# A change to a kernel

A Trainium2 kernel in raw Bass. Each change is traced through the code before it is run; then its result is given, and at the end why.

## The inputs

From the reference program:

~~~python
kernel_name = 'mk_xattn_ffn_d1_seqx_r4_b8bc81'
~~~

The reference program's inputs, by name, type and shape:

~~~text
x: float32 [8, 112, 1024]
ctx_4096: float32 [8, 375, 1024]
L0_xattn_Wq: float32 [1024, 4096]
L0_xattn_Wk: float32 [1024, 512]
L0_xattn_Wv: float32 [1024, 512]
L0_xattn_Wo: float32 [4096, 1024]
L0_ffn_gate_w: float32 [1024, 8]
L0_ffn_up_w: float32 [1024, 2048]
L0_ffn_down_w: float32 [2048, 1024]
L0_ffn_fc1_w: float32 [1024, 512]
L0_ffn_fc2_w: float32 [512, 1024]
L0_ffn_expert_w: float32 [512, 512]
L0_ffn_ln_gamma: float32 [1024]
L0_ffn_ln_beta: float32 [1024]
~~~

## The kernel

This version passes the check below. Parts that the changes do not touch are left out, as marked.

~~~python
from contextlib import ExitStack
import concourse.bass as bass
from concourse import mybir
F32 = mybir.dt.float32
F32R = mybir.dt.float32r
ALU = mybir.AluOpType
ACT = mybir.ActivationFunctionType
AX = mybir.AxisListType
P = 128
B, SQ, HID = 8, 112, 1024
SC = 375
NH, NKV, D = 32, 4, 128
G = NH // NKV
INT, LAT, NE = 2048, 512, 8
KEYS = SC + SQ
KP = 488
KT = KP // 4
ROWS = B * SQ
RT = ROWS // P
PARTS = ((0, 4 * P), (4 * P, ROWS))
NK = HID // P
QC = G * SQ
QT = QC // P
QH = QC // 2
SLAB = NK * P
SCALE = float(D) ** -0.5
XT_STORED = 16 * NK * 4
FREE = 16
EPS = 1e-5
T_Q = 0
T_WO = T_Q + NH
T_FC1 = T_WO + NKV * NK
T_EXP = T_FC1 + LAT // P
T_FC2 = T_EXP + LAT // P // 2
T_FFN = T_FC2 + HID // P // 2
N_SLABS = T_FFN + 4 * NK
EDGE = 4
SLAB_AT = (2 * list(range(EDGE)) + list(range(EDGE, NH - EDGE)) + 2 * list(range(NH - EDGE, NH))
# ... lines 39 to 41 left out
P_Q3 = P_Q2 + NH - 2 * EDGE
P_WO = P_Q3 + 2 * EDGE
P_SEG2 = P_WO + (NKV - 1) * NK
P_FC1 = P_SEG2 + 2 * NK
P_EXP = P_FC1 + 2 * (LAT // P)
P_FC2 = P_EXP + LAT // P // 2
P_FFN = P_FC2 + HID // P // 2
P_SEG3 = P_FFN + 3 * NK
N_POS = P_SEG3 + 2 * NK
assert N_POS == len(SLAB_AT)
def both(what, r):
    return [(what, r, 0), (what, r, 1)]
def weave(products, between):
    return [g for j, p in enumerate(products) for g in [p] + between.get(j, [])]
# ... lines 56 to 74 left out
C_Q2 = C_SEG1 + len(SEG1)
C_Q3 = C_Q2 + 2 * (NH - 2 * EDGE)
C_KV = C_Q3 + len(SEG_Q3)
C_WO = C_KV + 8 * B
C_SEG2 = C_WO + (NKV - 1) * 2 * NK
C_FFN = C_SEG2 + len(SEG2)
C_SEG3 = C_FFN + 3 * 2 * NK
WITH_HI = ("ln", "q", "n", "fc1", "exp")
def hi_before(segment, start):
    out = [start]
    for g in segment:
        out.append(out[-1] + (g[0] in WITH_HI))
    return out
# ... lines 88 to 90 left out
H_KV = H_Q3[-1]
H_SEG2 = hi_before(SEG2, H_KV + 8 * B)
H_FFN = H_SEG2[-1]
L_FFN = 2 * (LAT // P)
def xattn_ffn(nc, x, ctxT, slabs, wkv, gate, gamma, beta, out):
    with ExitStack() as top:
        def sb(name, cols, dt=F32):
            return top.enter_context(nc.sbuf_tensor(name, [P, cols], dt))
        def sem(name):
            return top.enter_context(nc.semaphore(name))
        def sems(name, n):
            return [sem(f"{name}{j}") for j in range(n)]
        def dram(name, shape):
            return nc.dram_tensor(name, shape, F32).ap()
# ... lines 105 to 111 left out
        RA = sb("act_region", 2 * 2 * NK * KP, F32R)
        RB = sb("mid_region", 16384, F32R)
        RC = sb("slab_split", 4 * SLAB, F32R)
        RD = sb("small_region", 2048, F32R)
        RAW = sb("slab_raw", 2 * SLAB)
        FB = sb("tile_region", 4096)
        YR = sb("y_region", NK * ROWS)
# ... lines 119 to 122 left out
        def part(t, at, n):
            return t[:, at:at + n]
        def rows_hl(region, tiles):
            views, at_ = [], 0
            for first, end in PARTS:
                n = tiles * (end - first)
                views.append([part(region, at_ + l * n, n).rearrange("p (k n) -> p k n", k=tiles) for l in range(2)])
                at_ += 2 * n
            return views
        XT = rows_hl(RA, NK)
        AT = [part(RA, l * NK * ROWS, NK * ROWS).rearrange("p (g n) -> p g n", g=G) for l in range(2)]
        HT = [[part(RA, (2 * j + l) * NK * KP, NK * KP).rearrange("p (k n) -> p k n", k=NK)
               for l in range(2)] for j in range(2)]
        IN = rows_hl(RA, NK)
        PIECE = 2 * 512
        WKV = [[part(RB, (2 * j + l) * PIECE, PIECE) for l in range(2)] for j in range(8)]
        at = 0
        QB = [part(RB, at + s * 2 * QC, 2 * QC) for s in range(2)]
        at += 4 * QC
        KB = [part(RB, at + s * 2 * KP, 2 * KP) for s in range(2)]
        at += 4 * KP
        VB = [part(RB, at + s * 8 * D, 8 * D) for s in range(2)]
        assert at + 16 * D <= 8 * PIECE
        PT = [part(RB, 8 * PIECE + l * 4 * QC, 4 * QC).rearrange("p (t n) -> p t n", t=4) for l in range(2)]
        X2 = rows_hl(RB, NK)
        WS = [[part(RC, (2 * s + l) * SLAB, SLAB) for l in range(2)] for s in range(2)]
        KVST = [[part(RD, (2 * s + l) * 512, 512) for l in range(2)] for s in range(2)]
        QSTV = [part(RD, s * 1024, 1024).rearrange("p (l n) -> p l n", l=2) for s in range(2)]
        KVSTV = QSTV
        GT = [part(RD, l * NK * P, NK * P).rearrange("p (k n) -> p k n", k=NK) for l in range(2)]
        RAWS = [part(RAW, s * SLAB, SLAB) for s in range(2)]
        PRAW = [part(FB, (j % 3) * PIECE, PIECE) for j in range(8)]
        CRAW = part(FB, 0, NK * SC).rearrange("p (k n) -> p k n", k=NK)
        PR = [part(FB, i * KP, KP) for i in range(QT)]
        XIN = [part(FB, s * HID, HID) for s in range(2)]
        XN = part(FB, 2 * HID, HID)
        BETA = part(FB, 3 * HID, HID)
        RWREP = part(FB, 0, ROWS).rearrange("p (r n) -> p r n", r=RT)
        RWB = part(FB, HID, ROWS)
        LGT = part(FB, 2 * HID, ROWS)
        RELU = part(FB, 3 * HID, 512)
        SQT = part(FB, 3 * HID + 512, 512)
        GAMMA = part(FB, 0, HID)
        XB = [part(FB, (1 + s) * HID, HID) for s in range(2)]
        CEN = part(FB, 3 * HID, HID)
        X7 = YR[:, :].rearrange("p (r n) -> p r n", r=RT)
        Y = YR[:, :].rearrange("p (k n) -> p k n", k=NK)
# ... lines 170 to 179 left out
        bank = [top.enter_context(nc.psum_tensor(f"bank{j}", [P, 512], F32)) for j in range(8)]
        GB = [bank[7], bank[3], bank[4], bank[5]]
        SB, AV = bank[0:3], bank[5:7]
        order = [GB[(C_WO + j) % 4] for j in range(4)]
        LAST_USE = [j for j in range(4) if order[j] is not bank[5]]
        TB = [order[j] for j in LAST_USE]
        LAST_USE.append([j for j in range(4) if order[j] is bank[5]][0])
        def gb(c):
            return GB[c % 4]
        s_x = sems("x_loaded", RT)
        s_raw = sems("slab_loaded", 2)
        s_piece = sems("kv_piece_loaded", 3)
        s_ctx = sem("ctx_loaded")
        s_lat = sems("latents_loaded", 2)
        s_xt = sem("xt_stored")
        s_qst = sems("q_stored", 2)
        s_kvst = sems("kv_stored", 2)
        s_qk = sems("qk_loaded", 2)
        s_v = sems("v_loaded", 2)
# ... lines 199 to 210 left out
        s_ev = sem("group_taken")
# ... lines 212 to 215 left out
        s_phi = sem("piece_hi")
        s_plo = sem("piece_lo")
# ... lines 218 to 225 left out
        s_t = sem("pT_done")
        s_pth = sem("pT_hi")
        s_ptl = sem("pT_lo")
        s_av = sem("av_done")
        s_avh = sem("av_hi")
        s_avl = sem("av_lo")
# ... lines 232 to 239 left out
        block = top.enter_context(nc.Block())
        def f32(ap):
            return ap.bitcast(F32)
        def row_tile(xt, l, r, h):
            return xt[r // 4][l][:, 4 * h:4 * h + 4, (r % 4) * P:(r % 4 + 1) * P]
        @block.sync
        def _(sp):
            def load_slab(p, s, slab):
                sp.wait_ge(s_wlo, p - 1)
                sp.dma_start(RAWS[s], slabs[slab]).then_inc(s_raw[s], 16)
            def next_slab(p):
                if p + 2 < N_POS:
                    load_slab(p + 2, p % 2, SLAB_AT[p + 2])
            def next_slabs(p0, n):
                assert SLAB_AT[p0 + 2:p0 + n + 2] == list(range(SLAB_AT[p0 + 2], SLAB_AT[p0 + 2] + n))
                with sp.Fori(0, n // 2) as i:
                    for s in range(2):
                        load_slab(p0 + 2 + 2 * i + s, s, SLAB_AT[p0 + 2] + 2 * i + s)
            def load_piece(j):
                if j >= 3:
                    sp.wait_ge(s_plo, j - 2)
                sp.dma_start(PRAW[j], wkv[j]).then_inc(s_piece[j % 3], 16)
            for r in range(RT):
                sp.dma_start(X7[:, r, :], x[r * P:(r + 1) * P, :]).then_inc(s_x[r], 16)
                if r in (3, 5):
                    s = (r - 3) // 2
                    sp.dma_start(RAWS[s], slabs[s]).then_inc(s_raw[s], 16)
            for j in range(3):
                load_piece(j)
            def store_q(kv, g, h, c, slot):
                sp.wait_ge(s_ev, c + 1)
                first, end = PARTS[h]
                sp.dma_start(q_d[kv, :, :, g, first:end],
                             f32(QSTV[slot][:, :, 0:end - first])).then_inc(s_qst[slot], 16)
            def store_q_of(segment, c0, p):
                for j, g in enumerate(segment):
                    if g[0] == "q" and g[1] == p:
                        store_q(g[2] // G, g[2] % G, g[3], c0 + j, g[1] % 2)
            pieces = {3: (3, 4), 4: (5, 6), 5: (7,)}
            for p in range(2 * EDGE):
                next_slab(p)
                for j in pieces.get(p, ()):
                    load_piece(j)
                store_q_of(SEG1, C_SEG1, p)
            sp.wait_ge(s_plo, 8)
            sp.dma_start(CRAW, ctxT[0]).then_inc(s_ctx, 16)
            def q_position(p, s, m_hi, m_lo, c):
                load_slab(p + 2, s, p + 2 - EDGE)
                for h in range(2):
                    store_q(m_hi, m_lo, h, c + h, h)
            def q_heads(kv, first, n):
                for g in range(first, first + n):
                    m = kv * G + g
                    q_position(m + EDGE, g % 2, kv, g, C_Q2 + 2 * (m - EDGE))
# ... lines 294 to 302 left out
            def latents(b, j):
                for l in range(2):
                    sp.dma_start(f32(HT[j][l][:, :, SC:KEYS]), xt_d[:, l, :, bass.ds(b * SQ, SQ)]).then_inc(s_lat[j], 16)
            for p in range(P_Q3, P_WO):
                next_slab(p)
                if p == P_Q3 + EDGE:
                    sp.wait_ge(s_mm, C_Q3 + EDGE)
                    sp.wait_ge(s_xt, XT_STORED)
                    latents(0, 0)
                store_q_of(SEG_Q3, C_Q3, p)
            def kv_batch(b, j, more):
                if more:
                    sp.wait_ge(s_mm, C_KV + 8 * b)
# ... lines 316 to 329 left out
            def load_qk(kv, b, n, s):
                for l in range(2):
                    sp.dma_start(f32(QB[s])[:, l * QC:(l + 1) * QC].rearrange("p (g c) -> p g c", g=G),
                                 q_d[kv, :, l, :, bass.ds(b * SQ, SQ)]).then_inc(s_qk[s], 16)
                sp.dma_start(f32(KB[s]), k_f[n]).then_inc(s_qk[s], 16)
            def load_v(n, s):
                sp.dma_start(f32(VB[s])[0:KT, :], v_f[n]).then_inc(s_v[s], 16)
# ... lines 337 to 350 left out
            def attention_loads(kv, b, n, s):
                sp.wait_ge(s_s, QT * n)
                load_qk(kv, b, n + 1, 1 - s)
                sp.wait_ge(s_av, 2 * n)
                load_v(n + 1, 1 - s)
            def loads_of_steps(kv, b0, n_steps):
                with sp.Fori(0, n_steps // 2) as i:
                    for j in range(2):
                        b = b0 + 2 * i + j
                        attention_loads(kv, b + 2, kv * B + b + 1, 1 - j)
# ... lines 361 to 415 left out
            def slab_lo(p, s):
                pool.wait_ge(s_whi, p + 1)
                pool.tensor_tensor(WS[s][1], RAWS[s], f32(WS[s][0]), ALU.subtract).then_inc(s_wlo, 1)
            def slabs_lo(p0, n):
                with pool.Fori(0, n // 2) as i:
                    for j in range(2):
                        slab_lo(p0 + 2 * i + j, 1 - j)
            def zero_pad(j):
                for l in range(2):
                    pool.memset(f32(HT[j][l][:, :, KEYS:KP]), 0.0).then_inc(s_pad, 1)
            def ctx_lo(b, j):
                pool.wait_ge(s_chi, b + 1)
                pool.tensor_tensor(HT[j][1][:, :, 0:SC], CRAW, f32(HT[j][0][:, :, 0:SC]),
                                   ALU.subtract).then_inc(s_clo, 1)
# ... lines 430 to 448 left out
            def p_normalise(n):
                for i in range(QT):
                    pool.wait_ge(s_rec, QT * n + i + 1)
                    pool.tensor_tensor(PR[i], PR[i], rrow[:, i:i + 1].broadcast_to([P, KP]),
                                       ALU.mult).then_inc(s_pn, 1)
# ... lines 454 to 476 left out
        def _(act):
            def slab_hi(p, s, c):
                act.wait_ge(s_raw[s], 8 * p + 16 - 8 * s)
                act.wait_ge(s_mm, c)
                act.activation(WS[s][0], RAWS[s], ACT.Copy).then_inc(s_whi, 1)
            def next_hi(p0, n, c0):
                with act.Fori(0, n // 2) as i:
                    for s in range(2):
                        slab_hi(p0 + 1 + 2 * i + s, 1 - s, c0 + 4 * i + 2 * s)
            def hi(c, dst, src, scale=1.0):
                act.wait_ge(s_mm, c + 1)
                act.activation(dst, src, ACT.Copy, scale=scale).then_inc(s_hi, 1)
            def sqrt_var(r, n):
                act.wait_ge(s_agg, n + 1)
                act.activation(sd[:, r:r + 1], mv[:, r, 1:2], ACT.Sqrt, bias=eps_ap).then_inc(s_sd, 1)
            def rows_hi(xt, r, h, c):
                hi(c, row_tile(xt, 0, r, h), gb(c)[:, :].rearrange("p (k n) -> p k n", k=4))
            def q_hi(c, c_static, h, slot, freed):
                act.wait_ge(s_qst[slot], FREE + freed)
                n = PARTS[h][1] - PARTS[h][0]
                hi(c, QSTV[slot][:, 0, 0:n], gb(c_static)[:, 0:n], SCALE)
            def split_piece(j):
                act.wait_ge(s_piece[j % 3], 16 * (j // 3 + 1))
                act.activation(WKV[j][0], PRAW[j], ACT.Copy).then_inc(s_phi, 1)
            eps_ap = small[:, 208:209]
            act.wait_ge(s_link, 1)
            seen = -1
            for r in range(2):
                sqrt_var(r, r)
            for j, g in enumerate(SEG1):
# ... lines 507 to 514 left out
                else:
                    _, p, m, h = g
                    slab_hi(p + 1, (p + 1) % 2, c)
                    q_hi(c, c, h, p % 2, 16 * (p // 2))
                    if h == 1:
                        split_piece(2 * m)
                        split_piece(2 * m + 1)
            def q_positions(i):
                for s in range(2):
                    c = C_Q2 + 4 * i + 2 * s
                    slab_hi(P_Q2 + 2 * i + s + 1, 1 - s, c)
                    for h in range(2):
                        q_hi(c + h, C_Q2 + 2 * s + h, h, h, 16 * EDGE + 32 * i + 16 * s)
            act.wait_ge(s_ev, C_Q2)
            with act.Fori(0, NK) as k:
                q_positions(k)
                for h, (first, end) in enumerate(PARTS):
                    for l in range(2):
                        act.dma_start(xt_d[:, l, k, first:end], f32(XT[h][l][:, k, :])).then_inc(s_xt, 16)
            with act.Fori(NK, (NH - 2 * EDGE) // 2) as i:
                q_positions(i)
            def ctx_hi(b, j, c):
                act.wait_ge(s_ctx, 16 * (b + 1))
                act.wait_ge(s_mm, c)
                act.activation(HT[j][0][:, :, 0:SC], CRAW, ACT.Copy).then_inc(s_chi, 1)
            for j, g in enumerate(SEG_Q3):
                _, p, m, h = g
# ... lines 542 to 547 left out
            def kv_hi(b, j, before, more):
                if more:
                    ctx_hi(b + 1, 1 - j, C_KV + 8 * b)
                for u in range(8):
                    s, c = u % 2, C_KV + u
                    p, n = (P, KP) if u < 4 else (KT, 512)
                    act.wait_ge(s_kvst[s], FREE + before + [0, 0, 16, 16, 32, 32, 64, 64][u])
                    hi(C_KV + 8 * b + u, KVST[s][0][0:p, 0:n], gb(c)[0:p, 0:n])
# ... lines 556 to 562 left out
            def exp(n, i):
                act.wait_ge(s_max, QT * n + i + 1)
                act.activation(PR[i][:, 0:KEYS], SB[i % 3][:, 0:KEYS], ACT.Exp, bias=negmax[:, i:i + 1],
                               accum_out=rowsum[:, i:i + 1]).then_inc(s_exp, 1)
            def attention(n, b, scores, av):
                for i in range(QT):
                    if av:
                        act.wait_ge(s_t, QT * (n - 1) + i + 1)
                        act.activation(PT[0][0:KT, :, i * P:(i + 1) * P],
                                       TB[i % 3][0:KT, :].rearrange("p (t n) -> p t n", t=4),
                                       ACT.Copy).then_inc(s_pth, 1)
                    if scores and i >= 1:
                        exp(n, i - 1)
                if scores:
                    exp(n, QT - 1)
                if av:
                    for a in range(2):
                        act.wait_ge(s_av, 2 * (n - 1) + a + 1)
                        act.activation(AT[0][:, 4 * a:4 * a + 4, bass.ds(b * SQ, SQ)],
                                       AV[a][:, 0:QH].rearrange("p (g n) -> p g n", g=4), ACT.Copy).then_inc(s_avh, 1)
            act.wait_ge(s_zero, 2)
            attention(0, 0, True, False)
            with act.Fori(0, NKV - 1) as kv:
                with act.Fori(0, B) as b:
                    attention(kv * B + b + 1, b, True, True)
                next_hi(P_WO + kv * NK, NK, C_WO + kv * 2 * NK)
            with act.Fori(0, B - 1) as b:
                attention((NKV - 1) * B + b + 1, b, True, True)
            attention(NKV * B, B - 1, False, True)
            act.wait_ge(s_misc, 32)
            act.wait_ge(s_gz, 1)
            act.activation(GT[0][:, :, 0:NE], gate_raw[:, :].rearrange("p (k e) -> p k e", k=NK),
                           ACT.Copy).then_inc(s_phi, 1)
            seen = -1
            for j, g in enumerate(SEG2):
# ... lines 598 to 612 left out
            def up(p0, c0):
                with act.Fori(0, NK // 2) as i:
                    for s in range(2):
                        m = 2 * i + s
                        slab_hi(p0 + 1 + m, 1 - s, c0 + 2 * m)
                        for h, (first, end) in enumerate(PARTS):
                            c, n = c0 + 2 * m + h, end - first
                            act.wait_ge(s_mm, c + 1)
                            act.activation(RELU[:, 0:n], gb(C_FFN + 2 * s + h)[:, 0:n], ACT.Relu).then_inc(s_relu, 1)
                            act.wait_ge(s_ev, c + 1)
                            act.activation(IN[h][0][:, m, :], SQT[:, 0:n], ACT.Copy).then_inc(s_hi, 1)
# ... lines 624 to 632 left out
        def _(dve):
            chain = [0]
            def link(ins):
                chain[0] += 1
                ins.then_inc(s_link, 1)
                dve.wait_ge(s_link, chain[0])
            def lo(c, h, dst, src, hi_of):
                dve.wait_ge(s_hi, h + 1)
                dve.tensor_tensor(dst, src, f32(hi_of), ALU.subtract).then_inc(s_ev, 1)
            def rows_lo(xt, r, h, c, nh):
                lo(c, nh, row_tile(xt, 1, r, h), gb(c)[:, :].rearrange("p (k n) -> p k n", k=4), row_tile(xt, 0, r, h))
            def mean_var(r, n, halves):
                for h in range(2):
                    ins = dve.bn_stats(stats[:, 6 * h:6 * h + 6], halves[h])
                link(ins)
                dve.bn_aggr(mv[:, r, :], stats).then_inc(s_agg, 1)
                dve.wait_ge(s_agg, n + 1)
            def reciprocal_sd(r, n):
                dve.wait_ge(s_sd, n + 1)
                link(dve.reciprocal(rs[:, r:r + 1], sd[:, r:r + 1]))
            def normalise(r, n, dst, src):
                reciprocal_sd(r, n)
                dve.tensor_scalar(dst, src, mv[:, r, 0:1], rs[:, r:r + 1], ALU.subtract, ALU.mult).then_inc(s_xn, 1)
            link(dve.memset(small[:, 208:209], EPS))
            def piece_lo(j):
                dve.wait_ge(s_phi, j + 1)
                dve.tensor_tensor(WKV[j][1], PRAW[j], f32(WKV[j][0]), ALU.subtract).then_inc(s_plo, 1)
            def q_lo(nh, c_static, h, slot):
                n = PARTS[h][1] - PARTS[h][0]
                dve.wait_ge(s_hi, nh + 1)
                dve.scalar_tensor_tensor(out=QSTV[slot][:, 1, 0:n], in0=gb(c_static)[:, 0:n], scalar=SCALE,
                                         in1=f32(QSTV[slot][:, 0, 0:n]), op0=ALU.mult, op1=ALU.subtract).then_inc(s_ev, 1)
            def x_stats(r):
                dve.wait_ge(s_x[r], 16)
                mean_var(r, r, [X7[:, r, 0:512], X7[:, r, 512:1024]])
# ... lines 668 to 670 left out
            for j, g in enumerate(SEG1):
# ... lines 672 to 680 left out
                else:
                    _, p, m, h = g
                    q_lo(H_SEG1[j], c, h, p % 2)
                    if h == 1:
                        piece_lo(2 * m)
                        piece_lo(2 * m + 1)
            with dve.Fori(0, (NH - 2 * EDGE) // 2) as i:
                for s in range(2):
                    for h in range(2):
                        q_lo(H_Q2 + 4 * i + 2 * s + h, C_Q2 + 2 * s + h, h, h)
            for j, g in enumerate(SEG_Q3):
                q_lo(H_Q3[j], C_Q3 + j, g[3], g[1] % 2)
            with dve.Fori(0, B) as b:
                for u in range(8):
# ... lines 695 to 697 left out
            def reciprocal_sum(n, i):
                dve.wait_ge(s_exp, QT * n + i + 1)
                dve.reciprocal(rrow[:, i:i + 1], rowsum[:, i:i + 1]).then_inc(s_rec, 1)
            def max_of(n, i):
                dve.wait_ge(s_s, QT * n + i + 1)
                dve.reduce_max(negmax[:, i:i + 1], SB[i % 3][:, 0:KEYS], AX.X, negate=True).then_inc(s_max, 1)
            def attention(n, b, scores, av):
                for i in range(QT):
                    if scores and i >= 1:
                        max_of(n, i - 1)
                    if av:
                        dve.wait_ge(s_pth, QT * (n - 1) + i + 1)
                        cols = slice(i * P, (i + 1) * P)
                        dve.tensor_tensor(PT[1][0:KT, :, cols], TB[i % 3][0:KT, :].rearrange("p (t n) -> p t n", t=4),
                                          f32(PT[0][0:KT, :, cols]), ALU.subtract).then_inc(s_ptl, 1)
                    if scores and i >= 3:
                        reciprocal_sum(n, i - 3)
                if scores:
                    max_of(n, QT - 1)
                    for i in range(QT - 3, QT):
                        reciprocal_sum(n, i)
                if av:
                    for a in range(2):
                        dve.wait_ge(s_avh, 2 * (n - 1) + a + 1)
                        at_ = (slice(None), slice(4 * a, 4 * a + 4), bass.ds(b * SQ, SQ))
                        dve.tensor_tensor(AT[1][at_], AV[a][:, 0:QH].rearrange("p (g n) -> p g n", g=4),
                                          f32(AT[0][at_]), ALU.subtract).then_inc(s_avl, 1)
            def add_to_y(c, c_static, m, h):
                dve.wait_ge(s_mm, c + 1)
                cols = slice(*PARTS[h])
                dve.tensor_tensor(Y[:, m, cols], Y[:, m, cols], gb(c_static)[:, 0:PARTS[h][1] - PARTS[h][0]],
                                  ALU.add).then_inc(s_ev, 1)
            def y_slabs(c0, c_static):
                with dve.Fori(0, NK // 2) as i:
                    for s in range(2):
                        for h in range(2):
                            add_to_y(c0 + 4 * i + 2 * s + h, c_static + 2 * s + h, 2 * i + s, h)
            dve.wait_ge(s_zero, 2)
            attention(0, 0, True, False)
            with dve.Fori(0, NKV - 1) as kv:
                with dve.Fori(0, B) as b:
                    attention(kv * B + b + 1, b, True, True)
                y_slabs(C_WO + kv * 2 * NK, C_WO)
            with dve.Fori(0, B - 1) as b:
                attention((NKV - 1) * B + b + 1, b, True, True)
            attention(NKV * B, B - 1, False, True)
            dve.wait_ge(s_phi, 9)
            dve.tensor_tensor(GT[1][:, :, 0:NE], gate_raw[:, :].rearrange("p (k e) -> p k e", k=NK),
                              f32(GT[0][:, :, 0:NE]), ALU.subtract).then_inc(s_gs, 1)
            def x2_tile(c, r, h):
                cols = slice(512 * h, 512 * h + 512)
                dve.wait_ge(s_mm, c + 1)
                if h == 0:
                    dve.wait_ge(s_xin[r % 2], 16 * (r // 2 + 1))
                dve.tensor_tensor(XIN[r % 2][:, cols], XIN[r % 2][:, cols], gb(c)[:, :], ALU.add).then_inc(s_ev, 1)
                if h == 1:
                    dve.wait_ge(s_ev, c + 1)
                    mean_var(r, RT + r, [XIN[r % 2][:, 0:512], XIN[r % 2][:, 512:1024]])
                    normalise(r, RT + r, XN, XIN[r % 2])
            def routing_weights(c):
                dve.tensor_copy(lg, gb(c)[:, 0:RT * NE]).then_inc(s_ev, 1)
                dve.wait_ge(s_ev, c + 1)
                for r in range(RT):
                    ins = dve.max(top8[:, r * NE:(r + 1) * NE], lg[:, r * NE:(r + 1) * NE])
                link(ins)
                best = top8.rearrange("p (r e) -> p r e", e=NE)
                link(dve.tensor_tensor(rw.rearrange("p (r e) -> p r e", e=1), best[:, :, 0:1], best[:, :, 1:2], ALU.add))
                for s in range(2):
                    dve.wait_ge(s_x2st[s], 16 * ((RT + 1 - s) // 2))
                for r in range(RT):
                    dve.tensor_scalar(RWREP[:, r, :], ones[:, :], rw[:, r:r + 1], None, ALU.mult).then_inc(s_rw, 1)
# ... lines 769 to 804 left out
            def up(f):
                with dve.Fori(0, NK // 2) as i:
                    for s in range(2):
                        for h, (first, end) in enumerate(PARTS):
                            n, w = f * 2 * NK + 4 * i + 2 * s + h, end - first
                            dve.wait_ge(s_lo, L_FFN + n)
                            dve.wait_ge(s_relu, n + 1)
                            dve.scalar_tensor_tensor(out=SQT[:, 0:w], in0=gb(C_FFN + 2 * s + h)[:, 0:w], scalar=0.0,
                                                     in1=RELU[:, 0:w], op0=ALU.max, op1=ALU.mult).then_inc(s_ev, 1)
                            dve.wait_ge(s_hi, H_FFN + n + 1)
                            dve.tensor_tensor(IN[h][1][:, 2 * i + s, :], SQT[:, 0:w], f32(IN[h][0][:, 2 * i + s, :]),
                                              ALU.subtract).then_inc(s_lo, 1)
# ... lines 817 to 842 left out
        def _(pe):
            def bank_free(c):
                pe.wait_ge(s_ev, c - 3)
            def three(out_ap, w, a, first, last):
                pe.matmul(out_ap, w[0], a[0], start=first, stop=False)
                pe.matmul(out_ap, w[0], a[1], start=False, stop=False)
                return pe.matmul(out_ap, w[1], a[0], start=False, stop=last)
            def product(s, acts, h, k0, nk, w0, c, c_static):
                bank_free(c)
                n = PARTS[h][1] - PARTS[h][0]
                for k in range(nk):
                    w = [WS[s][l][:, (w0 + k) * P:(w0 + k + 1) * P] for l in range(2)]
                    last = three(gb(c_static)[:, 0:n], w, [acts(l, k0 + k, h) for l in range(2)], k == 0, k == nk - 1)
                last.then_inc(s_mm, 1)
            def of_parts(tiles):
                return lambda l, k, h: tiles[h][l][:, k, :]
            def of_attention(l, k, h):
                return AT[l][:, k, PARTS[h][0]:PARTS[h][1]]
            seen = [-1]
            def slab_split(p):
                if seen[0] != p:
                    seen[0] = p
                    pe.wait_ge(s_wlo, p + 1)
            def transposes(c, src):
                if c >= 4:
                    bank_free(c)
                for k in range(4):
                    last = pe.transpose(gb(c)[:, k * P:(k + 1) * P], src(k), ident[:, :])
                last.then_inc(s_mm, 1)
# ... lines 872 to 894 left out
            def wkv(which, k, l, first, n):
                return WKV[which * 4 + k // 2][l][:, (k % 2) * 512 + first:(k % 2) * 512 + first + n]
            with pe.Fori(0, B // 2) as i:
                for j in range(2):
# ... lines 899 to 902 left out
                    for u in range(8):
                        bank_free(C_KV + 8 * b + u)
                        dst = gb(C_KV + u)
                        for k in range(NK):
# ... lines 907 to 909 left out
                            else:
                                last = three(dst[0:KT, :], [HT[j][l][:, k, (u - 4) * KT:(u - 3) * KT] for l in range(2)],
                                             [wkv(1, k, l, 0, 512) for l in range(2)], k == 0, k == NK - 1)
                        last.then_inc(s_mm, 1)
            def av(s, a, ts):
                for t in ts:
                    last = three(AV[a][:, 0:QH],
                                 [VB[s][0:KT, (l * 4 + t) * D:(l * 4 + t + 1) * D] for l in range(2)],
                                 [PT[l][0:KT, t, a * QH:(a + 1) * QH] for l in range(2)], t == 0, t == 3)
                return last
            def attention(n, s, loads, scores, with_av, ev):
                for i in range(QT):
                    if with_av:
                        pe.wait_ge(s_pn, QT * (n - 1) + i + 1)
                        if i < 3 and ev is not None:
                            pe.wait_ge(s_ev, ev - 3 + LAST_USE[i])
                        if i >= 3:
                            pe.wait_ge(s_ptl, QT * (n - 1) + i - 2)
                        for t in range(4):
                            last = pe.transpose(TB[i % 3][0:KT, t * P:(t + 1) * P], PR[i][:, t * KT:(t + 1) * KT],
                                                ident[:, :])
                        last.then_inc(s_t, 1)
                    if scores:
                        if i == 0:
                            pe.wait_ge(s_qk[s], loads)
                        if i >= 3 or with_av:
                            pe.wait_ge(s_exp, QT * n + max(i - 2, 0))
                        three(SB[i % 3][:, 0:KP], [QB[s][:, l * QC + i * P:l * QC + (i + 1) * P] for l in range(2)],
                              [KB[s][:, l * KP:(l + 1) * KP] for l in range(2)], True, True).then_inc(s_s, 1)
                    if with_av:
                        if i == 5:
                            pe.wait_ge(s_v[1 - s], loads_of_v(n, s))
                            pe.wait_ge(s_ptl, QT * (n - 1) + 4)
                            pe.wait_ge(s_avl, 1 + 2 * (n - 1))
                            if ev is not None:
                                pe.wait_ge(s_ev, ev - 3 + LAST_USE[3])
                            av(1 - s, 0, [0, 1])
                        if i == 6:
                            av(1 - s, 0, [2, 3]).then_inc(s_av, 1)
                            pe.wait_ge(s_ptl, QT * n)
                            av(1 - s, 1, range(4)).then_inc(s_av, 1)
            def loads_of_v(n, s):
                return 8 * (n + 1) if s == 1 else 8 * n
            def loads_of_qk(n, s):
                return 24 * (n + 1) if s == 1 else 24 * (n + 2)
            attention(0, 0, 48, True, False, None)
            with pe.Fori(0, NKV - 1) as kv:
                with pe.Fori(0, B // 2) as i:
                    for j in range(2):
                        n = kv * B + 2 * i + j + 1
                        attention(n, 1 - j, loads_of_qk(n, 1 - j), True, True,
                                  C_WO + kv * 2 * NK if j == 0 else None)
                with pe.Fori(0, NK // 2) as i:
                    for s in range(2):
                        m = 2 * i + s
                        pe.wait_ge(s_wlo, P_WO + kv * NK + m + 1)
                        for h in range(2):
                            pe.wait_ge(s_avl, 1 + 2 * B * kv + (10, 2 * B)[h])
                            product(s, of_attention, h, 0, G, 0, C_WO + kv * 2 * NK + 2 * m + h, C_WO + 2 * s + h)
            with pe.Fori(0, B // 2 - 1) as i:
                for j in range(2):
                    n = (NKV - 1) * B + 2 * i + j + 1
                    attention(n, 1 - j, loads_of_qk(n, 1 - j), True, True, C_SEG2 if j == 0 else None)
            n = NKV * B - 1
            attention(n, 1, loads_of_qk(n, 1), True, True, None)
            attention(n + 1, 0, 0, False, True, None)
            ev_of = {}
            for j, g in enumerate(SEG2):
                c, what = C_SEG2 + j, g[0]
# ... lines 979 to 1026 left out
            def layer(p0, c0, tiles, ready):
                with pe.Fori(0, NK // 2) as i:
                    for s in range(2):
                        m = 2 * i + s
                        pe.wait_ge(s_wlo, p0 + m + 1)
                        for h in range(2):
                            if ready is not None:
                                pe.wait_ge(s_lo, ready - 1 + h)
                            product(s, of_parts(tiles), h, 0, NK, 0, c0 + 2 * m + h, C_FFN + 2 * s + h)
# ... lines 1036 to 1049 left out
def kernel(x, ctx_4096, L0_xattn_Wq, L0_xattn_Wk, L0_xattn_Wv, L0_xattn_Wo, L0_ffn_gate_w, L0_ffn_up_w,
# ... lines 1051 to 1055 left out
    def tiles(w, nk, per):
        w = np.asarray(w)
        k, m = w.shape
        a = w.reshape(k // (nk * P), nk, P, m // (per * P), per, P)
        return a.transpose(0, 3, 2, 4, 1, 5).reshape(-1, P, per * nk * P)
# ... lines 1061 to 1066 left out
    wkv = np.concatenate([np.asarray(w).reshape(4, 2, P, 512).transpose(0, 2, 1, 3).reshape(4, P, 1024)
                          for w in (L0_xattn_Wk, L0_xattn_Wv)])
    ctxT = np.asarray(ctx_4096).reshape(B, SC, NK, P).transpose(0, 3, 2, 1)
# ... lines 1070 to 1074 left out
    for name, a in laid.items():
        a = np.ascontiguousarray(a)
        arrays[f"in_{name}"] = a
        args.append(nc.dram_tensor(f"in_{name}", a.shape, mb.dt.from_np(a.dtype), kind="ExternalInput").ap())
    args.append(nc.dram_tensor("out", (ROWS, HID), mb.dt.float32, kind="ExternalOutput").ap())
# ... lines 1080 to 1083 left out
~~~

## The check

Each version is built for the chip and then run in the instruction-level simulator with its race detector on. The run must end, and the outputs must be finite and agree with the reference within bounds. A version can fail by a data race, a semaphore race, a deadlock, NaN or inf, wrong values, a read of memory that it has not written, or a refusal by the build. The simulator fills memory that was never written with NaN and refuses most reads of bytes that still belong to an earlier tile.

## Change 1, to the kernel above

~~~diff
--- before.py
+++ after.py
@@ -564,7 +564,11 @@
                 act.wait_ge(s_max, QT * n + i + 1)
                 act.activation(PR[i][:, 0:KEYS], SB[i % 3][:, 0:KEYS], ACT.Exp, bias=negmax[:, i:i + 1],
                                accum_out=rowsum[:, i:i + 1]).then_inc(s_exp, 1)
-            def attention(n, b, scores, av):
+            def av_hi(n, b, a):
+                act.wait_ge(s_av, 2 * n + a + 1)
+                act.activation(AT[0][:, 4 * a:4 * a + 4, bass.ds(b * SQ, SQ)],
+                               AV[a][:, 0:QH].rearrange("p (g n) -> p g n", g=4), ACT.Copy).then_inc(s_avh, 1)
+            def attention(n, b, scores, av, pending=True):
                 for i in range(QT):
                     if av:
                         act.wait_ge(s_t, QT * (n - 1) + i + 1)
@@ -573,22 +577,25 @@
                                        ACT.Copy).then_inc(s_pth, 1)
                     if scores and i >= 1:
                         exp(n, i - 1)
+                    if av and pending and i == 3:
+                        av_hi(n - 2, b - 1, 1)
                 if scores:
                     exp(n, QT - 1)
                 if av:
-                    for a in range(2):
-                        act.wait_ge(s_av, 2 * (n - 1) + a + 1)
-                        act.activation(AT[0][:, 4 * a:4 * a + 4, bass.ds(b * SQ, SQ)],
-                                       AV[a][:, 0:QH].rearrange("p (g n) -> p g n", g=4), ACT.Copy).then_inc(s_avh, 1)
+                    av_hi(n - 1, b, 0)
             act.wait_ge(s_zero, 2)
             attention(0, 0, True, False)
             with act.Fori(0, NKV - 1) as kv:
-                with act.Fori(0, B) as b:
+                attention(kv * B + 1, 0, True, True, False)
+                with act.Fori(1, B) as b:
                     attention(kv * B + b + 1, b, True, True)
+                av_hi(kv * B + B - 1, B - 1, 1)
                 next_hi(P_WO + kv * NK, NK, C_WO + kv * 2 * NK)
-            with act.Fori(0, B - 1) as b:
+            attention((NKV - 1) * B + 1, 0, True, True, False)
+            with act.Fori(1, B - 1) as b:
                 attention((NKV - 1) * B + b + 1, b, True, True)
             attention(NKV * B, B - 1, False, True)
+            av_hi(NKV * B - 1, B - 1, 1)
             act.wait_ge(s_misc, 32)
             act.wait_ge(s_gz, 1)
             act.activation(GT[0][:, :, 0:NE], gate_raw[:, :].rearrange("p (k e) -> p k e", k=NK),
@@ -701,7 +708,12 @@
             def max_of(n, i):
                 dve.wait_ge(s_s, QT * n + i + 1)
                 dve.reduce_max(negmax[:, i:i + 1], SB[i % 3][:, 0:KEYS], AX.X, negate=True).then_inc(s_max, 1)
-            def attention(n, b, scores, av):
+            def av_lo(n, b, a):
+                dve.wait_ge(s_avh, 2 * n + a + 1)
+                at_ = (slice(None), slice(4 * a, 4 * a + 4), bass.ds(b * SQ, SQ))
+                dve.tensor_tensor(AT[1][at_], AV[a][:, 0:QH].rearrange("p (g n) -> p g n", g=4),
+                                  f32(AT[0][at_]), ALU.subtract).then_inc(s_avl, 1)
+            def attention(n, b, scores, av, pending=True):
                 for i in range(QT):
                     if scores and i >= 1:
                         max_of(n, i - 1)
@@ -710,6 +722,8 @@
                         cols = slice(i * P, (i + 1) * P)
                         dve.tensor_tensor(PT[1][0:KT, :, cols], TB[i % 3][0:KT, :].rearrange("p (t n) -> p t n", t=4),
                                           f32(PT[0][0:KT, :, cols]), ALU.subtract).then_inc(s_ptl, 1)
+                    if av and pending and i == 3:
+                        av_lo(n - 2, b - 1, 1)
                     if scores and i >= 3:
                         reciprocal_sum(n, i - 3)
                 if scores:
@@ -717,11 +731,7 @@
                     for i in range(QT - 3, QT):
                         reciprocal_sum(n, i)
                 if av:
-                    for a in range(2):
-                        dve.wait_ge(s_avh, 2 * (n - 1) + a + 1)
-                        at_ = (slice(None), slice(4 * a, 4 * a + 4), bass.ds(b * SQ, SQ))
-                        dve.tensor_tensor(AT[1][at_], AV[a][:, 0:QH].rearrange("p (g n) -> p g n", g=4),
-                                          f32(AT[0][at_]), ALU.subtract).then_inc(s_avl, 1)
+                    av_lo(n - 1, b, 0)
             def add_to_y(c, c_static, m, h):
                 dve.wait_ge(s_mm, c + 1)
                 cols = slice(*PARTS[h])
@@ -735,12 +745,16 @@
             dve.wait_ge(s_zero, 2)
             attention(0, 0, True, False)
             with dve.Fori(0, NKV - 1) as kv:
-                with dve.Fori(0, B) as b:
+                attention(kv * B + 1, 0, True, True, False)
+                with dve.Fori(1, B) as b:
                     attention(kv * B + b + 1, b, True, True)
+                av_lo(kv * B + B - 1, B - 1, 1)
                 y_slabs(C_WO + kv * 2 * NK, C_WO)
-            with dve.Fori(0, B - 1) as b:
+            attention((NKV - 1) * B + 1, 0, True, True, False)
+            with dve.Fori(1, B - 1) as b:
                 attention((NKV - 1) * B + b + 1, b, True, True)
             attention(NKV * B, B - 1, False, True)
+            av_lo(NKV * B - 1, B - 1, 1)
             dve.wait_ge(s_phi, 9)
             dve.tensor_tensor(GT[1][:, :, 0:NE], gate_raw[:, :].rearrange("p (k e) -> p k e", k=NK),
                               f32(GT[0][:, :, 0:NE]), ALU.subtract).then_inc(s_gs, 1)
@@ -917,7 +931,21 @@
                                  [VB[s][0:KT, (l * 4 + t) * D:(l * 4 + t + 1) * D] for l in range(2)],
                                  [PT[l][0:KT, t, a * QH:(a + 1) * QH] for l in range(2)], t == 0, t == 3)
                 return last
-            def attention(n, s, loads, scores, with_av, ev):
+            def av_first(n, s, ts):
+                if ts[0] == 0:
+                    pe.wait_ge(s_v[s], loads_of_v(n, s))
+                    pe.wait_ge(s_ptl, QT * n + 4)
+                    pe.wait_ge(s_avl, 1 + 2 * n)
+                last = av(s, 0, ts)
+                if ts[-1] == 3:
+                    last.then_inc(s_av, 1)
+            def av_second(n, s, ts):
+                if ts[0] == 0:
+                    pe.wait_ge(s_ptl, QT * (n + 1))
+                last = av(s, 1, ts)
+                if ts[-1] == 3:
+                    last.then_inc(s_av, 1)
+            def attention(n, s, scores, with_av, ev=None, pending=True):
                 for i in range(QT):
                     if with_av:
                         pe.wait_ge(s_pn, QT * (n - 1) + i + 1)
@@ -931,34 +959,28 @@
                         last.then_inc(s_t, 1)
                     if scores:
                         if i == 0:
-                            pe.wait_ge(s_qk[s], loads)
+                            pe.wait_ge(s_qk[s], 24 * (n + 1) if s == 1 else 24 * (n + 2))
                         if i >= 3 or with_av:
                             pe.wait_ge(s_exp, QT * n + max(i - 2, 0))
                         three(SB[i % 3][:, 0:KP], [QB[s][:, l * QC + i * P:l * QC + (i + 1) * P] for l in range(2)],
                               [KB[s][:, l * KP:(l + 1) * KP] for l in range(2)], True, True).then_inc(s_s, 1)
-                    if with_av:
-                        if i == 5:
-                            pe.wait_ge(s_v[1 - s], loads_of_v(n, s))
-                            pe.wait_ge(s_ptl, QT * (n - 1) + 4)
-                            pe.wait_ge(s_avl, 1 + 2 * (n - 1))
-                            if ev is not None:
-                                pe.wait_ge(s_ev, ev - 3 + LAST_USE[3])
-                            av(1 - s, 0, [0, 1])
-                        if i == 6:
-                            av(1 - s, 0, [2, 3]).then_inc(s_av, 1)
-                            pe.wait_ge(s_ptl, QT * n)
-                            av(1 - s, 1, range(4)).then_inc(s_av, 1)
+                    if with_av and pending and i in (0, 2):
+                        av_second(n - 2, s, [i, i + 1])
+                    if with_av and i in (4, 6):
+                        if i == 4 and ev is not None:
+                            pe.wait_ge(s_ev, ev - 3 + LAST_USE[3])
+                        av_first(n - 1, 1 - s, [i - 4, i - 3])
             def loads_of_v(n, s):
-                return 8 * (n + 1) if s == 1 else 8 * n
-            def loads_of_qk(n, s):
-                return 24 * (n + 1) if s == 1 else 24 * (n + 2)
-            attention(0, 0, 48, True, False, None)
+                return 8 * (n + 2) if s == 0 else 8 * (n + 1)
+            attention(0, 0, True, False)
             with pe.Fori(0, NKV - 1) as kv:
-                with pe.Fori(0, B // 2) as i:
+                n = kv * B
+                attention(n + 1, 1, True, True, C_WO + kv * 2 * NK, False)
+                with pe.Fori(0, B // 2 - 1) as i:
                     for j in range(2):
-                        n = kv * B + 2 * i + j + 1
-                        attention(n, 1 - j, loads_of_qk(n, 1 - j), True, True,
-                                  C_WO + kv * 2 * NK if j == 0 else None)
+                        attention(n + 2 + 2 * i + j, j, True, True)
+                attention(n + B, 0, True, True)
+                av_second(n + B - 1, 1, range(4))
                 with pe.Fori(0, NK // 2) as i:
                     for s in range(2):
                         m = 2 * i + s
@@ -966,13 +988,13 @@
                         for h in range(2):
                             pe.wait_ge(s_avl, 1 + 2 * B * kv + (10, 2 * B)[h])
                             product(s, of_attention, h, 0, G, 0, C_WO + kv * 2 * NK + 2 * m + h, C_WO + 2 * s + h)
+            n = (NKV - 1) * B
+            attention(n + 1, 1, True, True, C_SEG2, False)
             with pe.Fori(0, B // 2 - 1) as i:
                 for j in range(2):
-                    n = (NKV - 1) * B + 2 * i + j + 1
-                    attention(n, 1 - j, loads_of_qk(n, 1 - j), True, True, C_SEG2 if j == 0 else None)
-            n = NKV * B - 1
-            attention(n, 1, loads_of_qk(n, 1), True, True, None)
-            attention(n + 1, 0, 0, False, True, None)
+                    attention(n + 2 + 2 * i + j, j, True, True)
+            attention(n + B, 0, False, True)
+            av_second(n + B - 1, 1, range(4))
             ev_of = {}
             for j, g in enumerate(SEG2):
                 c, what = C_SEG2 + j, g[0]
~~~

### Trace

**Step 1. Hunks.**
- ACT: `av_hi(n, b, a)` is split out. Group 1 of step n-2 is taken at i == 3 of `attention(n, ...)`, and group 0 of n-1 at its end. Touches s_av, s_avh, AT[0], AV.
- ACT loops: the first step of each kv is peeled with `pending=False`, and a trailing `av_hi(..., 1)` is added.
- DVE: `av_lo` and its loops are reshaped the same way. Touches s_avh, s_avl, AT[1].
- PE: `av_first` and `av_second` replace the inline block. Group 1 moves into the next step at i = 0 and 2, group 0 to i = 4 and 6. Touches VB, PT, bank5, bank6, s_v, s_ptl, s_avl, s_av.
- PE loops: peeled, `loads_of_v` redefined, `ev` only on the peeled step, a trailing `av_second`.

**Step 2. Counts and slots.** `loads_of_v(0,0)` = 16, (1,1) = 16, (2,0) = 32, which is one 16 per `load_v` in a slot. The qk wait gives 48 at n=0, 48 at n=1 and 96 at n=2, for three DMAs per slot use. PE steps for kv=0 are 1, then 2..7, then 8. ACT runs 1, then b=1..7, giving 2..8. For the last kv, PE runs 25, 26..31, 32, and ACT and DVE do the same. `av_second(n - 2, s, ...)` uses slot s, and n-2 has the parity of n. The counts close.

**Step 3. Output columns and s_av order.** `attention(n, b)` handles step n-1 at column block b, so group 1 of n-2 goes to b-1. PE increments s_av in the order first(n-1), second(n-1), which are 2(n-1)+1 and 2(n-1)+2. `act.wait_ge(s_av, 2 * n + a + 1)` meets both. ACT raises s_avh in the same order for `av_lo`. Group 1 of batch 7 is completed by the trailing calls before the Wo products wait for s_avl. At h=1, kv=0 that wait is 1+16; all sixteen subtractions come from the peeled step, the loop and the trailing `av_lo`, and the leading 1 must come from an omitted line that the old count needed too.

**Step 4. Are PT columns overwritten before the late group 1 reads them?** Group 1 reads columns 448..895. In the next step ACT writes columns 0..383 for i=0..2, which group 1 does not read. The i=3 write, 384..511, waits for the i=3 transposes' s_t. PE issues those after `av_second(..., [2, 3])`. The Trainium skill page on TensorE states that matmuls start and complete in program order, so the reads are over. Group 0 reads 0..447 at i=4..6, and the next i=0 write waits for a later s_t. This closes.

**Step 5. AV banks and V reload.** `av_first(n-1)` waits `s_avl, 1 + 2 * n` with its own n, so both groups of the preceding step have been read. `av_second` of the same step follows that wait in PE order, so bank6 is free as well. V: SP waits `s_av, 2 * n` before `load_v(n + 1, 1 - s)`, so V(n-1) has been fully read. That count now comes in PE step n+1 at i=2, or, where step n+1 is a peeled one, from the trailing `av_second` just before it, and step n+1 needs only qk(n+1), which SP issues earlier. No cycle shows in the printed lines. The omitted SP lines 337 to 350 and 361 to 415 cannot be judged.

**Step 6. Does the i=3 placement deadlock?** In PE step n, i=2 issues scores 2 and then group 1. DVE at i=3 does `max_of(n, 2)`, the PT subtraction 3, then `av_lo`. ACT at i=3 copies PT 3, runs exp 2, then `av_hi`. PE i=3 transposes need s_ptl for i=0, and its scores need exp 0. Nothing there needs the pending group. PE waits for s_avl only at i=4. This closes.

**Step 7. What else did the removed waits protect?** The old i == 6 block had `pe.wait_ge(s_ptl, QT * n)` before the second AV group. It ordered PT for that group and also every TB bank before the next step's transposes. In the new code the equivalent, `pe.wait_ge(s_ptl, QT * (n + 1))` in `av_second`, runs in the next step at i=0, after that step's transposes and scores.

TB slot use: i=6 writes TB[0], since 6 % 3 = 0, and the next step's i=0 writes TB[0] again. The explicit guard `if i >= 3: pe.wait_ge(s_ptl, ...)` does not cover i=0.

Take PE `attention(2, 0, True, True)`, the first trip of kv=0. Its i=0 transposes wait only `s_pn >= 8`, with `ev` None. The last s_ptl waits in `attention(1, ...)` are i=6's `QT*0 + 4` = 4 and `av_first`'s 4. The i=6 tile's subtraction is s_ptl increment 7. Nothing waits for it before the transposes write TB[0].

**Step 8. Can another semaphore imply those reads?** `s_pn >= 8` comes from Pool after `s_rec >= 8`, which is DVE `reciprocal_sum(1, 0)`. DVE issues that at i=3 of `attention(1, ...)`, before its i=6 `tensor_tensor(PT[1]..., TB[0]...)`. It needs exp(1,0), which ACT runs at i=1, before its i=6 read of TB[0]. PE's scores at i=6 waited for `s_exp >= 11`, that is exp(1,3), which ACT runs at i=4. s_avl of 1 adds nothing. The stronger `s_exp >= 14` for step 2, which would at least order ACT's read, stands after the transposes.

So TB[0] is written by TensorE while ACT's copy and DVE's subtraction of tile 6 may still be reading it. Between them PE has only the scores of tile 6 and six group 0 matmuls, with no wait on either reader. Same bank and quadrants: the Trainium skill's PSUM page requires a semaphore guard per bank and quadrant and calls an overlap a `PSUM_COLLISION`. DVE could also subtract from the new tile.

**Step 9. Other trips.** The middle step n=5 has the same gap: the transposes need `s_pn >= 29`, while tile 6's subtraction is s_ptl 28. The last, n=32, has it too. The peeled steps are guarded, since the trailing `av_second` waits for all of s_ptl and `ev` follows. At i=1 and i=2 of a pending step, TB[1] and TB[2] are safe because `av_second` at i=0 has then waited.

**Step 10. Forecast.** Counts, V slots, PT and AV banks hold. The moved s_ptl wait leaves TB[0] unordered from the second attention step on. The missing edge is certain; corrupted values depend on timing. The omitted Pool lines 454 to 476 are the only place where an extra edge could enter, and the printed `p_normalise` has none. A data race on the transpose bank should be reported first.

Verdict before the run: it fails with a data race (chance of passing: 5 in 100).

### Result

The version failed with a data race.

~~~text
PsumBankConflict: PSUM bank conflict (core 0): Activation READ(bank4) and the earlier PE WRITE(bank4) both use PSUM bank 4, partitions 0-31, and nothing orders them: the earlier instruction is PE instruction #3214 and engine Activation is only synchronized with PE instructions through #3201.
Prior Instruction I-5445 :  PE Matmult out=[dt.float32@bank4_set+384:[[512, 122], [1, 128]]] in=[dt.float32@ident_set:[[128, 128], [1, 128]], dt.float32@tile_region_set+366:[[4096, 128], [1, 122]]] start_tensor_calc=True stop_tensor_calc=True is_transpose=True tile_size=(128, 128) tile_position=(0, 0)  update:S[pT_done]++1
Current Instruction I-1999 : ACT Activation wait:S[pT_done]>=R[Activation_tmp_1996] out=[dt.float32r@mid_region_set+8960:[[16384, 122], [896, 4], [1, 128]]] in=[dt.float32@bank4_set:[[512, 122], [1, 512]], 0, 1, 0] func=ActivationFunctionType.Copy  update:S[pT_hi]++1
~~~

## Trying a fix

Step 7 found this. Offset 366 is `PR[0]` with t = 3, so PE #3214 is the next step's i=0 transpose into `TB[0]`, bank 4; 8960 = 8192 + 768 is tile 6's `PT[0]`. A pending step must wait for `s_ptl` of all earlier tiles before transposing.

~~~diff
--- before.py
+++ after.py
@@ -950,4 +950,6 @@
                     if with_av:
                         pe.wait_ge(s_pn, QT * (n - 1) + i + 1)
+                        if i == 0 and pending:
+                            pe.wait_ge(s_ptl, QT * (n - 1))
                         if i < 3 and ev is not None:
                             pe.wait_ge(s_ev, ev - 3 + LAST_USE[i])
~~~

At n=2 the wait is 7, tile 6's subtraction, which follows ACT's copy through `s_pth`; `TB[1]` and `TB[2]` are covered too. Those readers need only transposes and scores that PE has already issued, so no cycle appears. Group 1 stays in the next step. Peeled steps have the trailing `av_second` wait. The left-out SP lines around `s_av`, or a second fault hidden behind this one, are the remaining risk, and a small one. Chance of passing: 89 in 100.

The patched version passed the check.

The run confirms the patch, though not on a chip: it cures the fault. It holds tile 0's transposes until the previous tile 6's readers are done; the scores behind them already waited for `s_exp`, whose last `exp` comes after those readers. Two forecast reasons are false. "Peeled steps have the trailing `av_second` wait" fails for n = 1, which has no earlier tile 6. "Need only transposes and scores" omits ACT's pending `av_hi` from n = 3 on, which waits for AV matmuls that PE has also issued.

## Why change 1 failed

The rule is the Trainium skill's, on its PSUM page: two engines' accesses to one bank and quadrant need a semaphore between them. The passing kernel had it in `pe.wait_ge(s_ptl, QT * n)` at `i == 6`, ahead of the next step's transposes.

A chip can be harmed: PE may overwrite tile 6 before it is read, or collide with the read, which that page describes as error 1004 with wrong read data.

The trace in hindsight. The forecast was right, by the true cause. Steps 7 and 8 decided it: `s_pn >= 8`, last `s_ptl` wait 4, tile 6 at 7, and `s_exp >= 14` placed too late all recount correctly. The message confirms the ACT side; the DVE side follows from the code.

Step 9 is false in one reason: "The peeled steps are guarded, since the trailing `av_second` waits". For n = 1 no `av_second` has run; no earlier tile 6 exists there. For 9, 17 and 25 it holds. Step 5's "step n+1 needs only qk(n+1)" holds only up to i = 3: at i = 4 `av_first` also waits for V(n), which SP issues ahead of qk(n+1), so no cycle follows.

Step 3's leading 1 of `s_avl` and the SP loads in step 5 rested on left-out lines. The patched version keeps `pending` and all the moved work and passes, so neither stopped the run.

To carry over. When deferred work carries a wait with it to a later point, list every buffer that wait protected, including banks reused in rotation across the step boundary (here tile 6 and the next tile 0), and find for each one a wait, new or implied by another, that stands before the first access that conflicts.
